# A change to a kernel

A Trainium2 kernel in raw Bass. Each change is traced through the code before it is run; then its result is given, and at the end why.

## The inputs

The reference program's inputs, by name, type and shape:

~~~text
x: float32 [2, 1024, 256]
cond_256: float32 [2, 64]
mask_SxS_bk1: bool [1024, 1024]
L0_cond_rms_w: float32 [256]
L0_cond_wg_W: float32 [256, 8]
L0_cond_wg_b: float32 [8]
L0_cond_gg_W: float32 [64, 8]
L0_cond_gg_b: float32 [8]
L0_cond_W1: float32 [8, 256, 512]
L0_cond_b1: float32 [8, 512]
L0_cond_W2: float32 [8, 512, 512]
L0_cond_b2: float32 [8, 512]
L0_cond_W3: float32 [8, 512, 256]
L0_cond_b3: float32 [8, 256]
L0_attn_Wqkv: float32 [256, 768]
L0_attn_bqkv: float32 [768]
L0_attn_Wg: float32 [256, 682]
L0_attn_bg: float32 [682]
L0_attn_Wu: float32 [256, 682]
L0_attn_bu: float32 [682]
L0_attn_Wd: float32 [682, 256]
L0_attn_bd: float32 [256]
L0_attn_g1: float32 [256]
L0_attn_b1: float32 [256]
L0_attn_g2: float32 [256]
L0_attn_b2: float32 [256]
L0_cond2_Wq: float32 [256, 256]
L0_cond2_Wk: float32 [256, 256]
L0_cond2_Wv: float32 [256, 256]
L0_cond2_Wo: float32 [256, 256]
L0_cond2_rms_scale: float32 [256]
L0_cond2_Wc: float32 [512, 64]
L0_cond2_bc: float32 [512]
L0_ffn_gate_w: float32 [16, 256]
L0_ffn_w_gate: float32 [16, 256, 128]
L0_ffn_w_up: float32 [16, 256, 128]
L0_ffn_w_down: float32 [16, 128, 256]
L0_ffn_sw_gate: float32 [256, 128]
L0_ffn_sw_up: float32 [256, 128]
L0_ffn_sw_down: float32 [128, 256]
~~~

## The kernel

This version passes the check below. Parts that the changes do not touch are left out, as marked.

~~~python
from contextlib import ExitStack
import concourse.bass as bass
from concourse import mybir
ALU = mybir.AluOpType
ACT = mybir.ActivationFunctionType
F32 = mybir.dt.float32
F32R = mybir.dt.float32r
BF16 = mybir.dt.bfloat16
I32 = mybir.dt.int32
U32 = mybir.dt.uint32
U8 = mybir.dt.uint8
AX = mybir.AxisListType
P = 128
GT = 512
ET = 256
PASSES = ((0, 0), (0, 1), (1, 0))
# ... lines 17 to 19 left out
        self.eng, self.sem, self.base, self.k = eng, sem, 0, 0
    def on(self, eng):
        self.eng = eng
        return self
    def link(self, ins):
        self.k += 1
        ins.then_inc(self.sem, 1)
        self.eng.wait_ge(self.sem, self.base + self.k)
def adaln_block(nc, d, out):
    T, D = d["x"].shape
    B = d["cond"].shape[0]
    S = T // B
    C = d["cond"].shape[1]
    NT, KC, G = T // P, D // P, T // GT
    TG = GT // P
    NB = NT // B
    E1, _, M1 = d["W1"].shape
    MC = M1 // P
# ... lines 38 to 40 left out
    E2, _, H2 = d["w_gate"].shape
    HD = 16
    NH = D // HD
    HC = NH // KC
    VW = HD + 2
    LW = D + 2
    QT = S // P
    with ExitStack() as ctx:
        def sem(name):
            return ctx.enter_context(nc.semaphore(name))
        def sb(name, shape, dt=F32):
            return ctx.enter_context(nc.sbuf_tensor(name, shape, dt))
        psum = ctx.enter_context(nc.psum_tensor("psum", [P, 8, GT], F32))
        ps = [psum[:, i, :] for i in range(8)]
        ident = sb("ident", [P, P])
        act_hi = sb("act_hi", [P, KC, T], F32R)
        act_lo = sb("act_lo", [P, KC, T], F32R)
        actT = (act_hi, act_lo)
        y = sb("y", [P, NT, D])
        TILES = 2 * T // ET + 2 * (E1 - 2) + 2
        LONG = (TILES + T // ET) * ET
        x_rows = nc.dram_tensor("x_rows", [LONG, D], F32, kind="Internal").ap()
        y_rows = nc.dram_tensor("y_rows", [LONG, D], F32, kind="Internal").ap()
        top2 = sb("top2", [P, NT, 8])
        place = sb("place", [P, NT, 2], U32)
        tiles = sb("tiles", [P, 3, E1], I32)
        dve_chain = Chain(None, sem("dve_chain"))
        turned, hi_done, lo_done = sem("tr_turned"), sem("tr_hi"), sem("tr_lo")
        turns_done = [0]
# ... lines 70 to 75 left out
                def _(pe):
                    for u in range(KC * G):
                        k, g = u % KC, u // KC
                        if u >= 4:
                            pe.wait_ge(lo_done, n0 + u - 3)
                        for j in range(TG):
                            t = pe.transpose(ps[u % 4][:, j * P:(j + 1) * P],
                                             src[:, g * TG + j, k * P:(k + 1) * P], ident[:, :])
                        t.then_inc(turned, 1)
                @block.scalar
                def _(act):
                    for u in range(KC * G):
                        k, g = u % KC, u // KC
                        act.wait_ge(turned, n0 + u + 1)
                        act.activation(act_hi[:, k, g * GT:(g + 1) * GT], ps[u % 4][:, :],
                                       ACT.Copy).then_inc(hi_done, 1)
                @block.vector
                def _(dve):
                    for u in range(KC * G):
                        k, g = u % KC, u // KC
                        sl = slice(g * GT, (g + 1) * GT)
                        dve.wait_ge(hi_done, n0 + u + 1)
                        dve.tensor_tensor(act_lo[:, k, sl], ps[u % 4][:, :], act_hi[:, k, sl],
                                          ALU.subtract).then_inc(lo_done, 1)
        def norm_rows(chain, act_req, act_ack, n_done, var_ap, tmp, eps, scale=1.0):
# ... lines 101 to 113 left out
                def sbl(name, shape, dt=F32):
                    return st.enter_context(nc.sbuf_tensor(name, shape, dt))
# ... lines 116 to 291 left out
        def stage_experts1():
            win, wsp = [sem(f"e1_win{n}") for n in range(3)], sem("e1_wsplit")
# ... lines 294 to 305 left out
            with ExitStack() as st:
                def sbl(name, shape, dt=F32):
                    return st.enter_context(nc.sbuf_tensor(name, shape, dt))
# ... lines 309 to 315 left out
                rawb, bias = sbl("e1_rawb", [P, 2, MC]), sbl("e1_bias", [P, 2, 2, MC])
                rawb3, bias3 = sbl("e1_rawb3", [P, D]), sbl("e1_bias3", [P, 2, D])
                block = st.enter_context(nc.Block())
                def experts(eng, between, step):
                    def turn(t, last):
                        for par in range(2):
                            e = bass.ds(2 * t + par, 1)
                            count = eng.value_load(tiles[0:1, 0, e], min_val=2, max_val=T // ET)
                            first = eng.value_load(tiles[0:1, 1, e], min_val=0, max_val=TILES - 3)
# ... lines 325 to 332 left out
                    first = eng.value_load(tiles[0:1, 1, E1 - 1:E1], min_val=0, max_val=TILES - 3)
# ... lines 334 to 339 left out
                def _(sp):
                    def load_weights(e):
                        for n, (name, (o, o_end, c)) in enumerate(zip(("W1", "W2", "W3"), PARTS)):
                            src = d[name].rearrange("e (c p) n -> p e c n", p=P)[:, bass.ds(e, 1), :, :]
# ... lines 344 to 369 left out
                def _(pe):
# ... lines 371 to 377 left out
                    def hidden(wt, o, kc, src, n, half):
                        for m in range(MC):
# ... lines 380 to 382 left out
                            bank = ps[c // 2][:, (c % 2) * ET:(c % 2 + 1) * ET]
# ... lines 384 to 412 left out
                def _(act):
# ... lines 414 to 418 left out
                    def step(n, par, par3, at):
# ... lines 420 to 422 left out
                        for c in range(CH):
# ... lines 424 to 428 left out
                            act.activation(u[:, c // 2, c % 2, :], ps[c // 2][:, (c % 2) * ET:(c % 2 + 1) * ET],
                                           ACT.Relu, bias=bias[:, par, c // MC, c % MC:c % MC + 1]).then_inc(evac, 1)
# ... lines 431 to 434 left out
                def _(pool):
# ... lines 436 to 442 left out
                    first = pool.value_load(tiles[0:1, 1, E1 - 1:E1], min_val=0, max_val=TILES - 3)
                    with pool.Fori(first + count + 1, LONG // ET) as n:
                        pool.dma_start(rows(y_rows, n), tile4(nobody)).then_inc(unused, 16)
                    def step(n, par, par3, _):
                        for c in range(CP):
# ... lines 448 to 450 left out
                            pool.tensor_tensor(h[1][:, k:k + 2, :], u[:, c, :, :], h[0][:, k:k + 2, :],
                                               ALU.subtract).then_inc(h_s, 1)
# ... lines 453 to 457 left out
                def _(dve):
# ... lines 459 to 461 left out
                    def split_weights(par, e, n):
# ... lines 463 to 469 left out
                        dve.tensor_tensor(w[par][1][:, o:o_end], raw[:, o:o_end], w[par][0][:, o:o_end],
                                          ALU.subtract).then_inc(wsp, 1)
                    def rows_lo(n):
                        dve.wait_ge(xhi, n + 1)
                        dve.tensor_tensor(xs[1][:, :, :], ps[5][:, :].rearrange("p (k t) -> p k t", k=KC),
                                          xs[0][:, :, :], ALU.subtract).then_inc(xsp, 1)
                    def hi(n, c):
                        h = (h1, h2)[c // (CP // 2)]
                        k = 2 * (c % (CP // 2))
                        dve.wait_ge(evac, (n + 1) * CH + 2 * c + 2)
                        dve.tensor_copy(h[0][:, k:k + 2, :], u[:, c, :, :]).then_inc(h_hi, 1)
                    def output(n, par3):
                        dve.wait_ge(o_ps, n + 1)
                        dve.wait_ge(stored, (n + 1) * 16)
                        dve.tensor_tensor(yo[:, :, :], ps[4][:, :].rearrange("p (j d) -> p j d", j=TT),
                                          bias3[:, par3, :].unsqueeze(1).to_broadcast([P, TT, D]),
                                          ALU.add).then_inc(o_add, 1)
                    def step(n, par, par3, at):
                        def next_weights(part):
                            if at is not None and not (at[2] and at[1]):
                                if part == 0:
                                    ch.base, ch.k = before + (2 * at[0] + at[1]) * 5, 0
                                split_weights(1 - par, 2 * at[0] + at[1] + 1, part)
                        for c in range(CP // 2):
                            hi(n, c)
                        next_weights(0)
                        output(n, par3)
                        rows_lo(n + 1)
                        next_weights(1)
                        for c in range(CP // 2, CP):
                            hi(n, c)
                        next_weights(2)
                    for n in range(3):
                        split_weights(0, 0, n)
                    before = ch.k
                    rows_lo(0)
# ... lines 506 to 607 stand in the diff
                        pool.memset(kt_s[p_][0][:, 2 * D:2 * D + 2].bitcast(F32), 0.0).then_inc(ones, 1)
                        pool.memset(kt_s[p_][1][:, 2 * D:2 * D + 2].bitcast(F32), 0.0).then_inc(ones, 1)
# ... lines 610 to 654 stand in the diff
                last = dve.bn_stats(stats[:, i, :], src[:, i, :])
            ch.link(last)
            for i in range(NT):
                last = dve.bn_aggr(mv[:, i, :], stats[:, i, :])
            ch.link(last)
            norm_rows(ch, req, ack, n_done, mv[:, :, 1], rstd[:, :], eps)
            for i in range(NT):
                last = dve.tensor_scalar(src[:, i, :], src[:, i, :], mv[:, i, 0:1], rstd[:, i:i + 1],
                                         ALU.subtract, ALU.mult)
            ch.link(last)
# ... lines 665 to 709 stand in the diff
            h32d, ops, used = sem("ff_h32"), sem("ff_ops"), sem("ff_used")
            req, ack, gin = sem("ff_req"), sem("ff_ack"), sem("ff_gin")
            padded = sem("ff_padded")
            with ExitStack() as st:
                def sbl(name, shape, dt=F32):
                    return st.enter_context(nc.sbuf_tensor(name, shape, dt))
                raw = sbl("ff_raw", [P, KC, F])
                wg = [sbl(f"ff_wg{h}", [P, KC, FC * P], F32R) for h in "hl"]
                wu = [sbl(f"ff_wu{h}", [P, KC, FC * P], F32R) for h in "hl"]
                wd = [sbl(f"ff_wd{h}", [P, FC, D], F32R) for h in "hl"]
                bg, bu = sbl("ff_bg", [P, FC]), sbl("ff_bu", [P, FC])
                sl_sb, h32 = sbl("ff_silusb", [P, 2, GT]), sbl("ff_h32sb", [P, 2, GT])
                hh = [sbl(f"ff_h{h}", [P, FC, GT], F32R) for h in "hl"]
                gb = sbl("ff_gb", [P, 3, D])
                stats, mv, rstd = sbl("ff_stats", [P, NT, 6]), sbl("ff_mv", [P, NT, 2]), sbl("ff_rstd", [P, NT])
                block = st.enter_context(nc.Block())
                @block.sync
                def _(sp):
                    sp.wait_ge(padded, 2)
                    sp.dma_start(raw[:, :, :], d["Wg"].rearrange("(k p) n -> p k n", p=P)).then_inc(w_in, 16)
                    for v, s_ in ((bg, "bg"), (bu, "bu")):
                        sp.dma_start(v[:, 0:FC - 1], d[s_ + "_cols"]).then_inc(gin, 16)
                        sp.dma_start(v[0:FR, FC - 1:FC], d[s_][(FC - 1) * P:F].rearrange("(p a) -> p a", a=1), allow_slow_non_contiguous=True).then_inc(gin, 16)
                    for n, name in enumerate(("g2", "be2", "bd")):
                        sp.dma_start(gb[:, n, :], d[name].partition_broadcast(P)).then_inc(gin, 16)
                    sp.wait_ge(wsp, 1)
                    sp.dma_start(raw[:, :, :], d["Wu"].rearrange("(k p) n -> p k n", p=P)).then_inc(w_in, 16)
                    sp.wait_ge(wsp, 2)
                    rawd = raw[:, :, :].rearrange("p k n -> p (k n)")
                    sp.dma_start(rawd[:, 0:(FC - 1) * D].rearrange("p (c n) -> p c n", n=D),
                                 d["Wd"][0:(FC - 1) * P].rearrange("(c p) n -> p c n", p=P)).then_inc(w_in, 16)
                    sp.wait_ge(wsp, 3)
                    sp.dma_start(rawd[0:FR, 0:D], d["Wd"][(FC - 1) * P:F]).then_inc(w_in, 16)
                @block.tensor
                def _(pe):
                    def up(s):
                        g, m = s // FC, s % FC
                        for v, (wt, bank) in enumerate(((wg, ps[s % 2]), (wu, ps[2 + s % 2]))):
                            if s == 0:
                                pe.wait_ge(wsp, v + 1)
# ... lines 750 to 756 left out
                    def down(g):
                        if g == 0:
                            pe.wait_ge(wsp, 4)
# ... lines 760 to 776 left out
                def _(act):
                    act.wait_ge(gin, 16 * 7)
                    for s in range(G * FC):
# ... lines 780 to 783 left out
                        act.activation(sl_sb[:, s % 2, :], ps[s % 2][:, :], ACT.Silu,
                                       bias=bg[:, m:m + 1]).then_inc(sil, 1)
# ... lines 786 to 788 left out
                def _(pool):
                    pool.memset(bg[:, FC - 1:FC], 0.0).then_inc(padded, 1)
                    pool.memset(bu[:, FC - 1:FC], 0.0).then_inc(padded, 1)
                    for s in range(G * FC):
                        m = s % FC
                        pool.wait_ge(hhi, s + 1)
                        pool.tensor_tensor(hh[1][:, m, :], h32[:, s % 2, :], hh[0][:, m, :],
                                           ALU.subtract).then_inc(hsp, 1)
# ... lines 797 to 840 left out
        def stage_residual():
            xin, radd = [sem(f"re_x{g}") for g in range(G)], sem("re_add")
            with ExitStack() as st:
# ... lines 844 to 846 left out
                def _(sp):
                    for g in range(G):
                        sp.dma_start(xk[:, g * TG:(g + 1) * TG, :], x_tok[:, g * TG:(g + 1) * TG, :]).then_inc(xin[g], 16)
                @block.vector
                def _(dve):
                    for g in range(G):
                        sl = slice(g * TG, (g + 1) * TG)
                        dve.wait_ge(xin[g], 16)
                        dve.tensor_tensor(y[:, sl, :], y[:, sl, :], xk[:, sl, :], ALU.add).then_inc(radd, 1)
        def stage_project(kT, v_tok, n_live, live_at, mbias, pen, onesb, identb):
            w_in, wsp = sem("pj_win"), sem("pj_wsplit")
            qps, qhi, qlo, vps, vev = (sem(f"pj_{x}") for x in ("qps", "qhi", "qlo", "vps", "vev"))
            m_in, cnt_in, cnt_ps, mready, cset = (sem(f"pj_{x}") for x in ("min", "cntin", "cntps", "mready", "cset"))
            with ExitStack() as st:
                def sbl(name, shape, dt=F32):
                    return st.enter_context(nc.sbuf_tensor(name, shape, dt))
# ... lines 863 to 867 left out
                cnt, rc, keys = sbl("pj_cnt", [P, QT]), sbl("pj_rc", [P, QT]), sbl("pj_keys", [P, QT])
# ... lines 869 to 873 left out
                def _(sp):
                    for n, name in enumerate(("WqT", "WkT", "WvT")):
                        sp.dma_start(raw[:, n, :, :], d[name].rearrange("(k p) n -> p k n", p=P)).then_inc(w_in, 16)
                    sp.dma_start(m32[:, :, :], d["mask"].rearrange("(q p) t -> p q t", p=P)).then_inc(m_in, 16)
                @block.gpsimd
                def _(pool):
                    pool.memset(one[:, :], 1.0).then_inc(cset, 1)
                    pool.iota(rank[:, :], pattern=[[1, QT]], base=0, channel_multiplier=0,
                              allow_small_or_imprecise_dtypes=True).then_inc(cset, 1)
# ... lines 883 to 909 left out
                def _(act):
                    for u in range(2 * KC * G):
                        m, g = u // G % KC, u % G
                        dst = (qp, kT)[u // (KC * G)][0]
                        act.wait_ge(qps, u + 1)
                        act.activation(dst[:, m, g * GT:(g + 1) * GT], ps[u % 4][:, :], ACT.Copy).then_inc(qhi, 1)
                    for i in range(NT):
                        act.wait_ge(vps, i + 1)
                        act.activation(v_tok[:, i, :], ps[4 + i % 3][:, 0:D], ACT.Copy).then_inc(vev, 1)
                @block.vector
                def _(dve):
# ... lines 921 to 924 left out
                    for u in range(2 * KC * G):
                        m, g = u // G % KC, u % G
                        hi, lo = (qp, kT)[u // (KC * G)]
# ... lines 928 to 955 left out
        def stage_attention(kT, v_tok, n_live, live_at, mbias, pen, identb):
# ... lines 957 to 960 left out
            with ExitStack() as st:
                def sbl(name, shape, dt=F32):
                    return st.enter_context(nc.sbuf_tensor(name, shape, dt))
# ... lines 964 to 1109 left out
                def _(dve):
# ... lines 1111 to 1114 left out
                    LAG = 4
# ... lines 1116 to 1165 left out
                def sbl(name, shape, dt=F32):
                    return st.enter_context(nc.sbuf_tensor(name, shape, dt))
# ... lines 1168 to 1177 left out
                def _(sp):
                    sp.dma_start(raw[:, :, :], d["WoT"].rearrange("(k p) n -> p k n", p=P)).then_inc(w_in, 16)
                    sp.dma_start(wc[:, :], d["WcT"]).then_inc(cin, 16)
                    sp.dma_start(cT[:, :], d["condT"]).then_inc(cin, 16)
                    sp.dma_start(bc[:, :], d["bc"].partition_broadcast(P)).then_inc(cin, 16)
                    sp.dma_start(rs[:, :], d["rms_scale"].partition_broadcast(P)).then_inc(cin, 16)
# ... lines 1184 to 1232 left out
        def stage_gate2(xc, comb):
            names = ("gin", "sq", "gate_rows", "gps", "gsp", "lps", "ein", "eout", "isq", "iroot")
            gin, sq, r1, gps, gsp, lps, ein, eout, isq, iroot = (sem(f"g2_{x}") for x in names)
            with ExitStack() as st:
                def sbl(name, shape, dt=F32):
                    return st.enter_context(nc.sbuf_tensor(name, shape, dt))
# ... lines 1239 to 1246 left out
                def _(sp):
                    sp.dma_start(gw[:, :], d["gate_w"]).then_inc(gin, 16)
# ... lines 1249 to 1306 left out
        def stage_experts2(comb):
            names = ("wsp", "dve", "hps", "sil", "h32", "hhi", "hsp", "ops", "used", "out")
            win = [sem(f"e2_win{n}") for n in range(2)]
            wsp, dch, hps, sil, h32d, hhi, hsp, ops, used, stored = (sem(f"e2_{x}") for x in names)
            LAG = 2
# ... lines 1312 to 1316 left out
            with ExitStack() as st:
                def sbl(name, shape, dt=F32):
                    return st.enter_context(nc.sbuf_tensor(name, shape, dt))
# ... lines 1320 to 1325 left out
                def _(sp):
                    def load(e, slot):
                        for name, o, c, n in (("w_gate", 0, KC, H2), ("w_up", OU, KC, H2), ("w_down", OD, 1, D)):
                            src = d[name].rearrange("e (c p) n -> p e c n", p=P)[:, bass.ds(e, 1), :, :]
# ... lines 1330 to 1399 left out
                def _(pool):
                    def body(s, step, *_):
                        if s is None:
                            return
                        pool.wait_ge(hhi, step + 1)
                        pool.tensor_tensor(hh[1][:, s % HS, :], h32[:, s % 2, :], hh[0][:, s % HS, :],
                                           ALU.subtract).then_inc(hsp, 1)
                    hidden_steps(pool, body)
                @block.vector
                def _(dve):
                    dve.nop().then_inc(h32d, 2)
                    dve.nop().then_inc(used, 4)
                    def split(par, loads, ch):
                        dve.wait_ge(win[par], 48 * loads)
                        ch.link(dve.tensor_copy(w[par][0][:, :], raw[:, par, :]))
                        dve.tensor_tensor(w[par][1][:, :], raw[:, par, :], w[par][0][:, :], ALU.subtract).then_inc(wsp, 1)
# ... lines 1416 to 1418 left out
                    def body(s, step, out_s, t, last_turn):
                        if s is not None:
# ... lines 1421 to 1424 left out
                            dve.tensor_tensor(h32[:, s % 2, :], ps[2 + s % 2][:, :], sl_sb[:, s % 2, :],
                                              ALU.mult).then_inc(h32d, 1)
                            dve.wait_ge(h32d, step + 3)
                            dve.tensor_copy(hh[0][:, s % HS, :], h32[:, s % 2, :]).then_inc(hhi, 1)
                        if out_s is not None:
                            g = out_s % G
                            first = (step - LAG) * TG
                            for j in range(TG):
                                i = g * TG + j
                                dve.wait_ge(ops, first + j + 1)
                                dve.wait_ge(used, first + 1)
                                dve.scalar_tensor_tensor(out=y[:, i, :], in0=ps[4 + j][:, 0:D],
                                                         scalar=comb[:, i, bass.ds(2 * t + out_s // G, 1)],
                                                         in1=y[:, i, :], op0=ALU.mult, op1=ALU.add).then_inc(used, 1)
                            if g == G - 1 and s is not None:
                                par = out_s // G
                                if not (last_turn and par):
                                    chains[par].base, chains[par].k = t + 1, 0
                                    split(par, t + 2, chains[par])
# ... lines 1444 to 1455 stand in the diff
        v_tok = sb("v_tok", [P, NT, D])
        with ExitStack() as st:
            def sbm(name, shape, dt=F32):
                return st.enter_context(nc.sbuf_tensor(name, shape, dt))
            kT = [sbm(f"kT{h}", [P, KC, T], F32R) for h in "hl"]
            mbias = sbm("mbias", [P, QT, S], BF16)
            n_live, live_at = sbm("n_live", [P, 1], I32), sbm("live_at", [P, 8], I32)
            pen, identb = sbm("pen", [P, QT]), sbm("identb", [P, P], BF16)
            stage_project(kT, v_tok, n_live, live_at, mbias, pen, None, identb)
            stage_attention(kT, v_tok, n_live, live_at, mbias, pen, identb)
        transpose_stage(v_tok)
        comb = sb("comb", [P, NT, E2 + 1])
# ... lines 1468 to 1509 left out
~~~

## The check

Each version is built for the chip and then run in the instruction-level simulator with its race detector on. The run must end, and the outputs must be finite and agree with the reference within bounds. A version can fail by a data race, a semaphore race, a deadlock, NaN or inf, wrong values, a read of memory that it has not written, or a refusal by the build. The simulator fills memory that was never written with NaN and refuses most reads of bytes that still belong to an earlier tile.

## Change 1, to the kernel above

~~~diff
--- before.py
+++ after.py
@@ -506,102 +506,203 @@
                     dve.wait_ge(zeroed, 5)
                     n = experts(dve, lambda *_: None, step)
                     output(n, 1)
-        def stage_combine():
-            gathered, added = [sem(f"co_in{g}") for g in range(G)], sem("co_add")
-            with ExitStack() as st:
-                two = st.enter_context(nc.sbuf_tensor("co_two", [P, NT, 2, D], F32))
-                block = st.enter_context(nc.Block())
-                @block.gpsimd
-                def _(pool):
-                    for i in range(NT):
-                        for n in range(2):
-                            pool.indirect_dma_start(
-                                out=two[:, i, n, :], out_offset=None, in_=y_rows,
-                                in_offset=bass.IndirectOffsetOnAxis(ap=place[:, i, n:n + 1], axis=0))\
-                                .then_inc(gathered[i // TG], 16)
-                @block.vector
-                def _(dve):
-                    for g in range(G):
-                        dve.wait_ge(gathered[g], 16 * 2 * TG)
-                        for i in range(g * TG, (g + 1) * TG):
-                            dve.tensor_scalar(y[:, i, :], two[:, i, 0, :], top2[:, i, 0:1], None,
-                                              ALU.mult).then_inc(added, 1)
-                        dve.wait_ge(added, (g + 1) * TG)
-                        for i in range(g * TG, (g + 1) * TG):
-                            dve.scalar_tensor_tensor(out=y[:, i, :], in0=two[:, i, 1, :], scalar=top2[:, i, 1:2],
-                                                     in1=y[:, i, :], op0=ALU.mult, op1=ALU.add)
         def weights_split(dve, ch, pairs, done):
             for raw, hi, lo in pairs:
                 ch.link(dve.tensor_copy(hi, raw))
                 dve.tensor_tensor(lo, raw, hi, ALU.subtract).then_inc(done, 1)
-        def stage_linear_attention():
-            kvh = [ctx.enter_context(nc.sbuf_tensor(f"la_kv{h}", [P, B, KC, LW], F32R)) for h in "hl"]
-            w_in, wsp = sem("la_win"), sem("la_wsplit")
-            qps, qu, qm, qe = sem("la_qps"), sem("la_qu"), sem("la_qm"), sem("la_qe")
-            kps, kt, ke, ks = sem("la_kps"), sem("la_kt"), sem("la_ke"), sem("la_ks")
-            kvps, kvs, ones = sem("la_kvps"), sem("la_kvs"), sem("la_ones")
+        def norm_root(chain, req, var_ap, tmp, eps, scale=1.0):
+            chain.eng.tensor_scalar(tmp, var_ap, scale, eps, ALU.mult, ALU.add).then_inc(req, 1)
+        def stage_linear_attention(qp):
+            gathered = [sem(f"la_in{g}") for g in range(G)]
+            w_in, wsp, ones, gin = sem("la_win"), sem("la_wsplit"), sem("la_ones"), sem("la_gin")
+            half, summed = sem("la_half"), sem("la_summed")
+            qps, qact, qsum, qhi = sem("la_qps"), sem("la_qact"), sem("la_qsum"), sem("la_qhi")
+            kps, kt, ke, ksum, khi = sem("la_kps"), sem("la_kt"), sem("la_ke"), sem("la_ksum"), sem("la_khi")
+            qlo, klo = [sem(f"la_qlo{n}") for n in range(2)], [sem(f"la_klo{n}") for n in range(2)]
+            kvps, kvdone, nps, nuse = sem("la_kvps"), sem("la_kvdone"), sem("la_nps"), sem("la_nuse")
+            rreq, root, normed = sem("la_rreq"), sem("la_root"), sem("la_normed")
+            n0 = turns_done[0]
+            turns_done[0] += 2 * KC * G
             with ExitStack() as st:
                 def sbl(name, shape, dt=F32):
                     return st.enter_context(nc.sbuf_tensor(name, shape, dt))
+                two = sbl("la_two", [P, NT, 2, D])
                 raw = sbl("la_raw", [P, KC, 3 * D])
                 w = [sbl(f"la_w{h}", [P, KC, 3 * D], F32R) for h in "hl"]
                 bq, bkv = sbl("la_bq", [P, KC]), sbl("la_bkv", [P, 2 * D])
-                qu_sb, qe_sb = sbl("la_qusb", [P, 2, GT]), sbl("la_qesb", [P, 2, GT])
-                kv32, kme = sbl("la_kv32", [P, 2, 2 * D]), sbl("la_kme", [P, 2, D])
+                qe_sb, qr_sb = sbl("la_qesb", [P, 2, GT]), sbl("la_qrsb", [P, 2, GT])
+                KS = 3
+                kv32, ke_sb = sbl("la_kv32", [P, KS, 2 * D]), sbl("la_kesb", [P, KS, D])
                 kt_s = [[sbl(f"la_kt{p}{h}", [P, 2 * D + 2], F32R) for h in "hl"] for p in range(2)]
+                kvh = [sbl(f"la_kv{h}", [P, B, KC, LW], F32R) for h in "hl"]
+                den = sbl("la_den", [P, NT])
+                stats, mv, rstd = sbl("la_stats", [P, NT, 6]), sbl("la_mv", [P, NT, 2]), sbl("la_rstd", [P, NT])
+                gb = sbl("la_gb", [P, 2, D])
                 block = st.enter_context(nc.Block())
                 NQ = KC * G
+                OL = NB // TG
+                KLAG = 2
+                order = []
+                for i in range(-1, NT):
+                    if i == -1:
+                        order += [("t", k) for k in range(KC)]
+                    elif i % TG == 0:
+                        order += [("q", i // TG * KC + k) for k in range(KC)]
+                    if i >= 0 and i % TG == 1 and i // TG + 1 < G:
+                        order += [("t", (i // TG + 1) * KC + k) for k in range(KC)]
+                    if i >= NT - TG:
+                        order += [("o", (i - NT + TG) * 2 + k) for k in range(2)]
+                for g in range(OL):
+                    order += [("o", NB + g * TG + j) for j in range(TG)] + [("r", g * KC + k) for k in range(KC)]
+                order += [("r", k) for k in range(OL * KC, NQ)]
+                assert B == 2 and NB == 2 * TG
+                bank_of = {u: ps[(0, 1, 2, 7)[n % 4]] for n, u in enumerate(order)}
+                before = {u: order[n - 4] for n, u in enumerate(order) if n >= 4}
+                def low_parts(eng, sems, n, total):
+                    eng.wait_ge(sems[n // (total // 2)], n % (total // 2) + 1)
+                def query_lo(eng, n):
+                    m, sl = split_at(n)
+                    eng.wait_ge(qhi, n + 1)
+                    eng.tensor_tensor(qp[1][:, m, sl], qr_sb[:, n % 2, :], qp[0][:, m, sl],
+                                      ALU.subtract).then_inc(qlo[n // (NQ // 2)], 1)
+                def keys_lo(eng, i):
+                    eng.wait_ge(khi, i + 1)
+                    eng.tensor_tensor(kt_s[i % 2][1][:, 0:2 * D], kv32[:, i % KS, :], kt_s[i % 2][0][:, 0:2 * D],
+                                      ALU.subtract).then_inc(klo[i // (NT // 2)], 1)
                 @block.sync
                 def _(sp):
                     sp.dma_start(raw[:, :, :], d["Wqkv"].rearrange("(k p) n -> p k n", p=P)).then_inc(w_in, 16)
                     sp.dma_start(bq[:, :], d["bq_cols"]).then_inc(w_in, 16)
                     sp.dma_start(bkv[:, :], d["bqkv"][D:3 * D].partition_broadcast(P)).then_inc(w_in, 16)
+                    for n, name in enumerate(("g1", "be1")):
+                        sp.dma_start(gb[:, n, :], d[name].partition_broadcast(P)).then_inc(gin, 16)
                 @block.tensor
                 def _(pe):
-                    pe.wait_ge(wsp, 1)
-                    for n in range(NQ):
-                        m, g = n % KC, n // KC
-                        if n >= 2:
-                            pe.wait_ge(qu, n - 1)
-                        for i, (k, (a, b)) in enumerate((k, p) for k in range(KC) for p in PASSES):
-                            last = pe.matmul(ps[n % 2][:, :], w[a][:, k, m * P:(m + 1) * P],
-                                             actT[b][:, k, g * GT:(g + 1) * GT], start=i == 0, stop=i == 3 * KC - 1)
-                        last.then_inc(qps, 1)
+                    def take(u):
+                        if u in before:
+                            kind, n = before[u]
+                            if kind in "tr":
+                                pe.wait_ge(lo_done, n0 + n + 1 + (NQ if kind == "r" else 0))
+                            elif kind == "q":
+                                pe.wait_ge(qact, n + 1)
+                            else:
+                                pe.wait_ge(nuse, n + 1)
+                        return bank_of[u]
+                    def turn(kind, g):
+                        pe.wait_ge((summed, normed)[kind == "r"], g + 1)
+                        for k in range(KC):
+                            bank = take((kind, g * KC + k))
+                            for j in range(TG):
+                                last = pe.transpose(bank[:, j * P:(j + 1) * P],
+                                                    y[:, g * TG + j, k * P:(k + 1) * P], ident[:, :])
+                            last.then_inc(turned, 1)
+                    def query(g):
+                        pe.wait_ge(lo_done, n0 + (g + 1) * KC)
+                        for m in range(KC):
+                            bank = take(("q", g * KC + m))
+                            for i, (k, (a, b)) in enumerate((k, p) for k in range(KC) for p in PASSES):
+                                last = pe.matmul(bank, w[a][:, k, m * P:(m + 1) * P],
+                                                 actT[b][:, k, g * GT:(g + 1) * GT], start=i == 0, stop=i == 3 * KC - 1)
+                            last.then_inc(qps, 1)
                     def project(i):
                         if i >= 2:
                             pe.wait_ge(kt, i - 1)
                         for n, (k, (a, b)) in enumerate((k, p) for k in range(KC) for p in PASSES):
-                            last = pe.matmul(ps[2 + i % 2][:, :], actT[a][:, k, i * P:(i + 1) * P],
+                            last = pe.matmul(ps[3 + i % 2], actT[a][:, k, i * P:(i + 1) * P],
                                              w[b][:, k, D:3 * D], start=n == 0, stop=n == 3 * KC - 1)
                         last.then_inc(kps, 1)
-                    project(0)
-                    for i in range(NT):
-                        if i + 1 < NT:
-                            project(i + 1)
-                        pe.wait_ge(ks, i + 1)
-                        b0, first, fin = i // NB, i % NB == 0, i % NB == NB - 1
+                    def keys_values(i):
+                        low_parts(pe, klo, i, NT)
+                        b, first, fin = i // NB, i % NB == 0, i % NB == NB - 1
                         if i == 0:
                             pe.wait_ge(ones, 6)
+                        if b and first:
+                            pe.wait_ge(kvdone, b)
                         for c in range(KC):
-                            for n, (a, b) in enumerate(PASSES):
-                                last = pe.matmul(ps[4 + 2 * (b0 % 2) + c][:, 0:LW], kt_s[i % 2][a][:, c * P:(c + 1) * P],
-                                                 kt_s[i % 2][b][:, D:D + LW], start=first and n == 0,
+                            for n, (p_, q_) in enumerate(PASSES):
+                                last = pe.matmul(ps[5 + c][:, 0:LW], kt_s[i % 2][p_][:, c * P:(c + 1) * P],
+                                                 kt_s[i % 2][q_][:, D:D + LW], start=first and n == 0,
                                                  stop=fin and n == 2)
                         last.then_inc(kvps, 1)
+                    def output(i):
+                        if i % NB == 0:
+                            pe.wait_ge(kvdone, i // NB + 1)
+                            low_parts(pe, qlo, (i // NB + 1) * OL * KC - 1, NQ)
+                        bank = take(("o", i))
+                        for n, (c, (a, b)) in enumerate((c, p) for c in range(KC) for p in PASSES):
+                            last = pe.matmul(bank[:, 0:LW], qp[a][:, c, i * P:(i + 1) * P],
+                                             kvh[b][:, i // NB, c, :], start=n == 0, stop=n == 3 * KC - 1)
+                        last.then_inc(nps, 1)
+                    turn("t", 0)
+                    pe.wait_ge(wsp, 1)
+                    for i in range(NT):
+                        if i % TG == 0:
+                            query(i // TG)
+                        project(i)
+                        if i >= KLAG:
+                            keys_values(i - KLAG)
+                        if i % TG == 1 and i // TG + 1 < G:
+                            turn("t", i // TG + 1)
+                        if i >= NT - TG:
+                            for k in range(2):
+                                output((i - NT + TG) * 2 + k)
+                    for i in range(NT - KLAG, NT):
+                        keys_values(i)
+                    for i in range(NB, NT):
+                        output(i)
+                        if i % TG == TG - 1:
+                            turn("r", i // TG - OL)
+                    for g in range(OL, G):
+                        turn("r", g)
+                def turned_bank(n):
+                    return bank_of[("t", n) if n < NQ else ("r", n - NQ)]
+                def split_at(n):
+                    return n % KC, slice(n // KC % G * GT, (n // KC % G + 1) * GT)
                 @block.scalar
                 def _(act):
-                    act.wait_ge(w_in, 48)
-                    for n in range(NQ):
+                    def halves(g):
+                        act.wait_ge(gathered[g], 16 * 2 * TG)
+                        for i in range(g * TG, (g + 1) * TG):
+                            act.activation(y[:, i, :], two[:, i, 0, :], ACT.Copy, scale=top2[:, i, 0:1]).then_inc(half, 1)
+                    def hi(n):
+                        k, sl = split_at(n)
+                        act.wait_ge(turned, n0 + n + 1)
+                        act.activation(act_hi[:, k, sl], turned_bank(n), ACT.Copy).then_inc(hi_done, 1)
+                    def query(n):
                         act.wait_ge(qps, n + 1)
                         if n >= 2:
-                            act.wait_ge(qe, n - 1)
-                        act.activation(qu_sb[:, n % 2, :], ps[n % 2][:, :], ACT.Identity,
-                                       bias=bq[:, n % KC:n % KC + 1]).then_inc(qu, 1)
-                        act.wait_ge(qm, 2 * n + 1)
-                        act.activation(qe_sb[:, n % 2, :], qe_sb[:, n % 2, :], ACT.Exp).then_inc(qm, 1)
-                    for i in range(NT):
-                        act.wait_ge(ke, 2 * i + 1)
-                        act.activation(kme[:, i % 2, :], kme[:, i % 2, :], ACT.Exp).then_inc(ke, 1)
+                            low_parts(act, qlo, n - 2, NQ)
+                        act.activation(qe_sb[:, n % 2, :], bank_of["q", n], ACT.Exp,
+                                       bias=bq[:, n % KC:n % KC + 1])
+                        act.activation(qr_sb[:, n % 2, :], bank_of["q", n], ACT.Relu,
+                                       bias=bq[:, n % KC:n % KC + 1]).then_inc(qact, 1)
+                    def keys(i):
+                        act.wait_ge(kt, i + 1)
+                        if i >= KS:
+                            act.wait_ge(ksum, i - KS + 1)
+                        act.activation(ke_sb[:, i % KS, :], kv32[:, i % KS, 0:D], ACT.Exp).then_inc(ke, 1)
+                    act.wait_ge(w_in, 48)
+                    halves(0)
+                    for k in range(KC):
+                        hi(k)
+                    for i in range(NT):
+                        g = i // TG
+                        if i % TG == 0:
+                            for k in range(KC):
+                                query(g * KC + k)
+                        keys(i)
+                        if i % TG == 1 and g + 1 < G:
+                            halves(g + 1)
+                            for k in range(KC):
+                                hi((g + 1) * KC + k)
+                    for g in range(G):
+                        act.wait_ge(rreq, g + 1)
+                        act.activation(rstd[:, g * TG:(g + 1) * TG], rstd[:, g * TG:(g + 1) * TG], ACT.Sqrt).then_inc(root, 1)
+                        if g >= OL - 1 and g + 1 < G:
+                            for k in range(KC):
+                                hi(NQ + (g + 1 - OL) * KC + k)
+                    for k in range(OL * KC, NQ):
+                        hi(NQ + k)
                 @block.gpsimd
                 def _(pool):
                     for p_ in range(2):
@@ -610,45 +711,132 @@
                     pool.wait_ge(ones, 4)
                     for p_ in range(2):
                         pool.memset(kt_s[p_][0][:, 2 * D:2 * D + 1].bitcast(F32), 1.0).then_inc(ones, 1)
+                    for i in range(NT):
+                        for n in range(2):
+                            pool.indirect_dma_start(
+                                out=two[:, i, n, :], out_offset=None, in_=y_rows,
+                                in_offset=bass.IndirectOffsetOnAxis(ap=place[:, i, n:n + 1], axis=0))\
+                                .then_inc(gathered[i // TG], 16)
+                    for i in range(NT // 2, NT):
+                        if i % TG == 0:
+                            for n in range(i // TG * KC, (i // TG + 1) * KC):
+                                query_lo(pool, n)
+                        keys_lo(pool, i)
                 @block.vector
                 def _(dve):
                     ch = dve_chain.on(dve)
+                    def combine(g):
+                        dve.wait_ge(half, (g + 1) * TG)
+                        for i in range(g * TG, (g + 1) * TG):
+                            last = dve.scalar_tensor_tensor(out=y[:, i, :], in0=two[:, i, 1, :], scalar=top2[:, i, 1:2],
+                                                            in1=y[:, i, :], op0=ALU.mult, op1=ALU.add)
+                        last.then_inc(summed, 1)
+                    def lo(n):
+                        k, sl = split_at(n)
+                        dve.wait_ge(hi_done, n0 + n + 1)
+                        dve.tensor_tensor(act_lo[:, k, sl], turned_bank(n), act_hi[:, k, sl],
+                                          ALU.subtract).then_inc(lo_done, 1)
+                    def query(n):
+                        m, sl = split_at(n)
+                        dve.wait_ge(qact, n + 1)
+                        dve.scalar_tensor_tensor(out=qr_sb[:, n % 2, :], in0=qe_sb[:, n % 2, :], scalar=1.0,
+                                                 in1=qr_sb[:, n % 2, :], op0=ALU.min, op1=ALU.add).then_inc(qsum, 1)
+                        dve.wait_ge(qsum, n + 1)
+                        dve.tensor_copy(qp[0][:, m, sl], qr_sb[:, n % 2, :]).then_inc(qhi, 1)
+                        if n < NQ // 2:
+                            query_lo(dve, n)
+                    def bias(i):
+                        dve.wait_ge(kps, i + 1)
+                        if i >= KS:
+                            low_parts(dve, klo, i - KS, NT)
+                        dve.tensor_tensor(kv32[:, i % KS, :], ps[3 + i % 2], bkv[:, :], ALU.add).then_inc(kt, 1)
+                    def keys(i):
+                        s_ = i % KS
+                        dve.wait_ge(ke, i + 1)
+                        ch.link(dve.tensor_scalar(kv32[:, s_, 0:D], kv32[:, s_, 0:D], 0.0, None, ALU.max))
+                        dve.scalar_tensor_tensor(out=kv32[:, s_, 0:D], in0=ke_sb[:, s_, :], scalar=1.0,
+                                                 in1=kv32[:, s_, 0:D], op0=ALU.min, op1=ALU.add).then_inc(ksum, 1)
+                        dve.wait_ge(ksum, i + 1)
+                        if i >= 2:
+                            dve.wait_ge(kvps, i - 1)
+                        dve.tensor_copy(kt_s[i % 2][0][:, 0:2 * D], kv32[:, s_, :]).then_inc(khi, 1)
+                        if i < NT // 2:
+                            keys_lo(dve, i)
+                    def finish(b):
+                        dve.wait_ge(kvps, (b + 1) * NB)
+                        for c in range(KC):
+                            ch.link(dve.tensor_copy(kvh[0][:, b, c, :], ps[5 + c][:, 0:LW]))
+                            last = dve.tensor_tensor(kvh[1][:, b, c, :], ps[5 + c][:, 0:LW], kvh[0][:, b, c, :], ALU.subtract)
+                        last.then_inc(kvdone, 1)
+                    def output(i):
+                        bank = bank_of["o", i]
+                        dve.wait_ge(nps, i + 1)
+                        ch.link(dve.tensor_scalar(den[:, i:i + 1], bank[:, D:D + 1], 1e-6, None, ALU.add))
+                        ch.link(dve.reciprocal(den[:, i:i + 1], den[:, i:i + 1]))
+                        dve.scalar_tensor_tensor(out=y[:, i, :], in0=bank[:, 0:D], scalar=den[:, i:i + 1],
+                                                 in1=y[:, i, :], op0=ALU.mult, op1=ALU.add).then_inc(nuse, 1)
+                        dve.wait_ge(nuse, i + 1)
+                        ch.link(dve.bn_stats(stats[:, i, :], y[:, i, :]))
+                        ch.link(dve.bn_aggr(mv[:, i, :], stats[:, i, :]))
+                        if i % TG == TG - 1:
+                            sl = slice(i + 1 - TG, i + 1)
+                            norm_root(ch, rreq, mv[:, sl, 1], rstd[:, sl], 1e-5)
+                    def norm(g):
+                        norm_group(ch, y, g, mv, rstd, gb, root, g + 1).then_inc(normed, 1)
                     dve.wait_ge(w_in, 48)
                     weights_split(dve, ch, [(raw[:, :, :], w[0][:, :, :], w[1][:, :, :])], wsp)
-                    for n in range(NQ):
-                        m, g = n % KC, n // KC
-                        sl = slice(g * GT, (g + 1) * GT)
-                        dve.wait_ge(qu, n + 1)
-                        dve.tensor_scalar(qe_sb[:, n % 2, :], qu_sb[:, n % 2, :], 0.0, None, ALU.min).then_inc(qm, 1)
-                        dve.wait_ge(qm, 2 * n + 2)
-                        ch.link(dve.scalar_tensor_tensor(out=qu_sb[:, n % 2, :], in0=qu_sb[:, n % 2, :], scalar=0.0,
-                                                         in1=qe_sb[:, n % 2, :], op0=ALU.max, op1=ALU.add))
-                        ch.link(dve.tensor_copy(qp[0][:, m, sl], qu_sb[:, n % 2, :]))
-                        dve.tensor_tensor(qp[1][:, m, sl], qu_sb[:, n % 2, :], qp[0][:, m, sl],
-                                          ALU.subtract).then_inc(qe, 1)
-                        dve.wait_ge(qe, n + 1)
-                    for i in range(NT):
-                        s_ = i % 2
-                        dve.wait_ge(kps, i + 1)
-                        dve.tensor_tensor(kv32[:, s_, :], ps[2 + s_][:, :], bkv[:, :], ALU.add).then_inc(kt, 1)
-                        dve.wait_ge(kt, i + 1)
-                        dve.tensor_scalar(kme[:, s_, :], kv32[:, s_, 0:D], 0.0, None, ALU.min).then_inc(ke, 1)
-                        dve.wait_ge(ke, 2 * i + 2)
-                        ch.link(dve.scalar_tensor_tensor(out=kv32[:, s_, 0:D], in0=kv32[:, s_, 0:D], scalar=0.0,
-                                                         in1=kme[:, s_, :], op0=ALU.max, op1=ALU.add))
-                        if i >= 2:
-                            dve.wait_ge(kvps, i - 1)
-                        ch.link(dve.tensor_copy(kt_s[s_][0][:, 0:2 * D], kv32[:, s_, :]))
-                        dve.tensor_tensor(kt_s[s_][1][:, 0:2 * D], kv32[:, s_, :], kt_s[s_][0][:, 0:2 * D],
-                                          ALU.subtract).then_inc(ks, 1)
-                        dve.wait_ge(ks, i + 1)
-                    for b in range(B):
-                        dve.wait_ge(kvps, (b + 1) * NB)
-                        for c in range(KC):
-                            bank = ps[4 + 2 * (b % 2) + c][:, 0:LW]
-                            ch.link(dve.tensor_copy(kvh[0][:, b, c, :], bank))
-                            ch.link(dve.tensor_tensor(kvh[1][:, b, c, :], bank, kvh[0][:, b, c, :], ALU.subtract))
-            return kvh
+                    combine(0)
+                    for k in range(KC):
+                        lo(k)
+                    for i in range(NT):
+                        g = i // TG
+                        if i % TG == 0:
+                            for k in range(KC):
+                                query(g * KC + k)
+                        bias(i)
+                        if i == NB + KLAG:
+                            finish(0)
+                        if i:
+                            keys(i - 1)
+                        if i % TG == 1 and g + 1 < G:
+                            combine(g + 1)
+                            for k in range(KC):
+                                lo((g + 1) * KC + k)
+                        if i > NT - TG:
+                            for k in range(2):
+                                output((i - NT + TG - 1) * 2 + k)
+                    keys(NT - 1)
+                    for k in range(2):
+                        output(NB - 2 + k)
+                    finish(1)
+                    dve.wait_ge(gin, 32)
+                    for g in range(OL):
+                        norm(g)
+                    for i in range(NB, NT):
+                        output(i)
+                        if i % TG == TG - 1:
+                            for k in range(KC):
+                                lo(NQ + (i // TG - OL) * KC + k)
+                    for g in range(OL, G):
+                        norm(g)
+                    for k in range(OL * KC, NQ):
+                        lo(NQ + k)
+        def norm_group(ch, src, g, mv, rstd, gb, root, n_root, extra=None):
+            dve = ch.eng
+            sl = slice(g * TG, (g + 1) * TG)
+            dve.wait_ge(root, n_root)
+            ch.link(dve.reciprocal(rstd[:, sl], rstd[:, sl]))
+            for i in range(g * TG, (g + 1) * TG):
+                last = dve.tensor_scalar(src[:, i, :], src[:, i, :], mv[:, i, 0:1], rstd[:, i:i + 1],
+                                         ALU.subtract, ALU.mult)
+            ch.link(last)
+            row = lambda n: gb[:, n, :].unsqueeze(1).to_broadcast([P, TG, D])
+            ch.link(dve.tensor_tensor(src[:, sl, :], src[:, sl, :], row(0), ALU.mult))
+            last = dve.tensor_tensor(src[:, sl, :], src[:, sl, :], row(1), ALU.add)
+            if extra is not None:
+                ch.link(last)
+                last = dve.tensor_tensor(src[:, sl, :], src[:, sl, :], extra[:, sl, :], ALU.add)
+            return last
         def layer_norm(ch, dve, act_sems, src, stats, mv, rstd, gb, n_done, eps=1e-5):
             req, ack = act_sems
             for i in range(NT):
@@ -665,45 +853,6 @@
             for n, op in enumerate((ALU.mult, ALU.add)):
                 ch.link(dve.tensor_tensor(src[:, :, :], src[:, :, :],
                                           gb[:, n, :].unsqueeze(1).to_broadcast([P, NT, D]), op))
-        def stage_linear_out(kvh):
-            nps, nuse = sem("lo_ps"), sem("lo_used")
-            req, ack, gin = sem("lo_req"), sem("lo_ack"), sem("lo_gin")
-            with ExitStack() as st:
-                def sbl(name, shape, dt=F32):
-                    return st.enter_context(nc.sbuf_tensor(name, shape, dt))
-                den = sbl("lo_den", [P, NT])
-                stats, mv, rstd = sbl("lo_stats", [P, NT, 6]), sbl("lo_mv", [P, NT, 2]), sbl("lo_rstd", [P, NT])
-                gb = sbl("lo_gb", [P, 2, D])
-                block = st.enter_context(nc.Block())
-                @block.sync
-                def _(sp):
-                    for n, name in enumerate(("g1", "be1")):
-                        sp.dma_start(gb[:, n, :], d[name].partition_broadcast(P)).then_inc(gin, 16)
-                @block.tensor
-                def _(pe):
-                    for i in range(NT):
-                        if i >= 4:
-                            pe.wait_ge(nuse, i - 3)
-                        for n, (c, (a, b)) in enumerate((c, p) for c in range(KC) for p in PASSES):
-                            last = pe.matmul(ps[i % 4][:, 0:LW], qp[a][:, c, i * P:(i + 1) * P],
-                                             kvh[b][:, i // NB, c, :], start=n == 0, stop=n == 3 * KC - 1)
-                        last.then_inc(nps, 1)
-                @block.scalar
-                def _(act):
-                    act.wait_ge(req, 1)
-                    act.activation(rstd[:, :], rstd[:, :], ACT.Sqrt).then_inc(ack, 1)
-                @block.vector
-                def _(dve):
-                    ch = dve_chain.on(dve)
-                    for i in range(NT):
-                        dve.wait_ge(nps, i + 1)
-                        ch.link(dve.tensor_scalar(den[:, i:i + 1], ps[i % 4][:, D:D + 1], 1e-6, None, ALU.add))
-                        ch.link(dve.reciprocal(den[:, i:i + 1], den[:, i:i + 1]))
-                        dve.scalar_tensor_tensor(out=y[:, i, :], in0=ps[i % 4][:, 0:D], scalar=den[:, i:i + 1],
-                                                 in1=y[:, i, :], op0=ALU.mult, op1=ALU.add).then_inc(nuse, 1)
-                    dve.wait_ge(nuse, NT)
-                    dve.wait_ge(gin, 32)
-                    layer_norm(ch, dve, (req, ack), y, stats, mv, rstd, gb, 1)
         def stage_feed_forward():
             w_in, wsp = sem("ff_win"), sem("ff_wsplit")
             hps, sil, hsp, hhi = sem("ff_hps"), sem("ff_silu"), sem("ff_hsplit"), sem("ff_hhi")
@@ -1444,12 +1593,8 @@
                     hidden_steps(dve, body)
         stage_gate1()
         stage_experts1()
-        stage_combine()
         qp = [sb(f"qp{h}", [P, KC, T], F32R) for h in "hl"]
-        transpose_stage(y)
-        kvh = stage_linear_attention()
-        stage_linear_out(kvh)
-        transpose_stage(y)
+        stage_linear_attention(qp)
         stage_feed_forward()
         stage_residual()
         transpose_stage(y)
~~~

### Trace

1. Hunks in order.
 - Hunk 1 deletes `stage_combine`, along with its `added` waits. It adds `norm_root` and rewrites `stage_linear_attention(qp)`, which now holds gather, combine, turn, projection, keys/values, output, norm and second turn. New buffers are `la_two`, `qr_sb`, `ke_sb`, 3-slot `kv32`, `den`, stats and `gb`. Banks are 0, 1, 2, 7 rotating, 3/4 for projection, 5/6 for kv. New semaphores include `half`, `summed`, `qact`, `qlo[2]`, `klo[2]`, `kvdone`, `root` and `normed`.
 - Hunk 2 adds pool gathers, pool low parts, the new DVE program and `norm_group`.
 - Hunk 3 deletes `stage_linear_out`.
 - Hunk 4 drops both `transpose_stage(y)` calls and the old stages.

2. Sizes. `assert B == 2 and NB == 2 * TG` with TG=4 gives NB=8, NT=16, G=4. `w[b][:, k, D:3*D]` into a 512-wide bank gives D=256, KC=2, NQ=8, OL=2. `live_at` with 8 columns agrees with QT=8. Stage space is about 90 KB: two 32768, raw 6144, w 12288, q pairs 8192, kv32 and ke_sb 9216, kt_s 8224, kvh 8256, the rest about 4.7 KB. The printed persistent tensors are about 83 KB, so the sum is far below 208 KB. Semaphores grow from 23 to 30 here.

3. Bank rotation. `order` is t0 t1 q0 q1 t2 t3 q2 q3 t4 t5 q4 q5 t6 t7 q6 q7 o0..o7 o8..o11 r0 r1 o12..o15 r2 r3 r4..r7. PE issues turn 0, query 0, projects 0 and 1, turn 1 and so on. At i=12 it issues query 3 then outputs 0 and 1, and at i=13 no turn since G is reached. The two lists agree.

4. Does `take` name the last reader? t2 waits `lo_done` n0+1, and the DVE low part itself waited for ACT's `hi_done`. q2 waits `qact` 1, raised by the Relu after the Exp; the Trainium skill (PSUM page) gives ScalarE a strict FIFO queue. o0 follows t6 and waits n0+7. o2 follows q6 and waits `qact` 7. r0 follows o8 and waits `nuse` 9. o14 (index 32) follows r0 and waits n0+8+1. r6 follows r2 and waits n0+11. Every reuse of banks 0, 1, 2, 7 has its wait.

5. Fixed banks. `project(i)` waits `kt` i-1, so bias(i-2) has left the bank. Banks 5/6: `keys_values(8)` waits `kvdone` 1, raised by the last read in `finish(0)`, which waits `kvps` 8. No bank has two engines at once; ACT and DVE reads of a turned bank are ordered by `hi_done`.

6. Combine. Who orders DVE's read of `two[:, i, 1, :]`, since DVE waits only on `half`? ACT waits `gathered[g]` for 16*8=128, the full total of eight gathers, before the activations that raise `half`. The order carries through. `summed` sits on the last of four DVE instructions and `turn` waits g+1. The old scale by `top2[:, i, 0:1]` becomes a per-partition scale of an ACT Copy; the Trainium skill (ScalarE page) allows a pointer scale.

7. Query slots. ACT query(n) for n>=2 waits low part n-2. n=2 gives `qlo[0]`>=1, n=5 gives `qlo[0]`>=4, n=6 gives `qlo[1]`>=1, n=7 gives >=2. DVE writes `qlo[0]` (n<4) and Pool `qlo[1]` (4..7), so each semaphore has one incrementer. The math is relu(x)+min(exp x, 1), equal to the old max(x,0)+exp(min(x,0)). `qsum` and `qhi` order the in-place sum, the copy and the low part.

8. Key slots. bias(i) overwrites `kv32[i%3]` after low part i-3; i=3 waits `klo[0]`>=1, i=10 waits >=8, i=11 waits `klo[1]`>=1. ACT read that slot before `ke`, which keys(i-3) awaited. `ke_sb[i%3]` is rewritten after `ksum` i-2. `kt_s[i%2][0]` is rewritten after `kvps` i-1, and Pool's write of `kt_s[i%2][1]` follows `khi` i+1, hence the same wait. The ones columns are finished by `ones` 6, which PE awaits before its first kv matmul.

9. Deadlock at the start? ACT: halves 0, hi 0, hi 1, query 0 and 1, keys 0. DVE: split, combine 0, lo 0 and 1, query 0 and 1, bias 0, bias 1, keys 0, combine 1. PE: turn 0, query 0, projects 0 and 1, turn 1 awaiting `summed` 2. Keys 0 needs only `kt` 1, so combine 1 comes, then PE's keys_values 0 finds `klo[0]` 1. It runs.

10. Middle, i=8..12. Pool order is query_lo 4, 5, keys_lo 8..11, query_lo 6, 7. keys_lo(11) waits `khi` 12, which DVE gives only after query 6 and 7 at i=12. Do those need query_lo 6? DVE query(7) needs `qact` 8, ACT query(7) needs only low part 5, already done. keys_values(8) at PE i=10 needs `kvdone` 1; DVE finish(0) at i=10 needs `kvps` 8 from PE i=9. No circle.

11. End of the loop. PE i=14 output 4 needs `nuse` 1, from DVE i=13, which needs project 13 and `kvps` 11. PE i=15 output 6 needs `nuse` 3 from DVE i=14. keys(15) needs `kvps` 14, issued at PE i=15. Then keys_values 14 and 15, DVE outputs 6 and 7, finish(1) at `kvps` 16. Output 8 waits `kvdone` 2 and `qlo[1]` 4.

12. Tail. ACT takes `rreq` 1 and 2, then hi 8 and 9, awaiting turned n0+9. PE turn r0 needs `normed` 1, given by norm(0) after `root` 1. DVE's lo 8 and 9 stand after output 11 and before output 12, and PE's output 14 needs lo 8, already past. `rreq` 3 precedes hi 10 and 11; PE's r2 needs `normed` 2 and `nuse` 13. norm(2) needs `root` 3, which ACT makes before hi 10. norm(3) needs `root` 4, made after hi 11, whose turn needs nothing from norm(3). Then r4..r7 drain.

13. Overwrites in the tail. actT is rewritten by hi(8) only after a later PE transpose; the Trainium skill (TensorE page) says matmuls end in program order, so every projection has read it. y[i] is changed by output(i) after `nps`, later than every t turn. In `norm_group` each dependent DVE step is linked: reciprocal, scale, gain; the bias add carries `normed`. `mv` and `rstd` are linked or pass through `rreq`/`root`. `gb` waits `gin` 32.

14. Counters and names. `turns_done` advances 16, equal to the two removed stages of 8; `turned`, `hi_done` and `lo_done` each rise 16. `split_at` and `norm_group` are defined before they are called. kvh now lives only in the stage, and its only reader is there. Pool's compute operands are all SBUF.

15. Forecast. The riskiest new access is the DVE/Pool split of low parts over shared `kt_s` and `kv32` slots; `low_parts` with a semaphore per half closes it. The remaining doubt is in unprinted build limits. The change should pass.

Verdict before the run: it passes the check (chance of passing: 87 in 100).

### Result

The version passed the check.

## Why change 1 passed

A near version deadlocked:

~~~text
DeadlockException: Deadlock detected!
simulate(): machine quiescent with 37 timeline(s) still parked — deadlock:
  core 0 I-3935: parked on SemWait { wait: SyncWait { sync_type: semaphore, id: 169, ant_name: Some("la_nuse"), wait_mode: sem_ge_imm, wait_value: Some(13), wait_reg: None }, receive_overhead_ns: 29 }
  core 0 I-4098: parked on SemWait { wait: SyncWait { sync_type: semaphore, id: 170, ant_name: Some("la_rreq"), wait_mode: sem_ge_imm, wait_value: Some(4), wait_reg: None }, receive_overhead_ns: 8 }
[cut]
~~~

From that version to this one:

~~~diff
--- before.py
+++ after.py
@@ -553,5 +553,7 @@
                     if i >= NT - TG:
                         order += [("o", (i - NT + TG) * 2 + k) for k in range(2)]
-                order += [("o", NB + k) for k in range(NB)] + [("r", k) for k in range(NQ)]
+                for g in range(OL):
+                    order += [("o", NB + g * TG + j) for j in range(TG)] + [("r", g * KC + k) for k in range(KC)]
+                order += [("r", k) for k in range(OL * KC, NQ)]
                 assert B == 2 and NB == 2 * TG
                 bank_of = {u: ps[(0, 1, 2, 7)[n % 4]] for n, u in enumerate(order)}
@@ -649,5 +651,7 @@
                     for i in range(NB, NT):
                         output(i)
-                    for g in range(G):
+                        if i % TG == TG - 1:
+                            turn("r", i // TG - OL)
+                    for g in range(OL, G):
                         turn("r", g)
                 def turned_bank(n):
@@ -695,5 +699,8 @@
                         act.wait_ge(rreq, g + 1)
                         act.activation(rstd[:, g * TG:(g + 1) * TG], rstd[:, g * TG:(g + 1) * TG], ACT.Sqrt).then_inc(root, 1)
-                    for k in range(NQ):
+                        if g >= OL - 1 and g + 1 < G:
+                            for k in range(KC):
+                                hi(NQ + (g + 1 - OL) * KC + k)
+                    for k in range(OL * KC, NQ):
                         hi(NQ + k)
                 @block.gpsimd
~~~

The easiest place to break was the tail, where DVE runs `lo(8)` and `lo(9)` between `output(11)` and `output(12)`.

The rule comes from the code. Each engine meets its waits in program order, so whatever `lo(8)` needs must not stand behind anything from `output(12)` on. `lo(8)` needs `hi(8)`, and `hi(8)` needs PE's turn r0.

Here r0 comes right after o8..o11. The unit four places before it is o8, so it waits `nuse` 9, which is already reached. ACT issues `hi(8)` and `hi(9)` after `rreq` 2, through `if g >= OL - 1 and g + 1 < G:`. Output 7 raised that count.

In the near version r0 followed o15. Its predecessor in the bank was o12, hence the parked wait on `la_nuse` 13, which only DVE's output 12 can raise. ACT kept every `hi` behind the fourth root, hence the parked wait on `la_rreq` 4, which output 15 raises. DVE was likely parked in `lo(8)` before both; its line is cut. Each wait closes a circle of its own, so the `order`, PE and ACT hunks are all needed.

The second group also drains: r2 waits `nuse` 13, `hi(10)` follows `rreq` 3, and `root` 4 is needed only by `norm(3)`, after `lo(11)`.

On a chip. No chip run of this version is shown, and a pass in the simulator leaves that open.

The trace in hindsight. The forecast was right. Step 12 decided it. It places `lo` 8 and 9 "after output 11 and before output 12", puts `hi` 8 and 9 behind `rreq` 2, and gives r2 `nuse` 13; all of these recount correctly. Steps 3 and 4 supply the unit order and r0's wait on o8 (`nuse` 9). Step 15 named the DVE/Pool low parts as riskiest, while the near run shows how narrow the tail was. Step 14 leans on left-out lines for the `turns_done` advance of the removed `transpose_stage` calls, and step 2 infers D=256 from the bank width. The pass settles step 15's doubt about build limits.

To carry over. When stages are merged and one engine's program interleaves two kinds of work, check that the producer engines interleave them at the same point, and recompute each bank-reuse wait from the new order for a circle.
